# Splitting the 125-partition Sync and Scalar queue transfers into 112-row and 13-row pieces, with their semaphore counts

A Trainium2 kernel in raw Bass, reviewed for correctness before it was run.

## The reference

~~~python
import numpy as np
import jax
import jax.numpy as jnp
def _softmax(x, axis=-1):
    return jax.nn.softmax(x, axis=axis)
def _gelu(x):
    return jax.nn.gelu(x, approximate=True)
def _silu(x):
    return jax.nn.silu(x)
def _sigmoid(x):
    return jax.nn.sigmoid(x)
def _layernorm(x, axis=-1, eps=1e-05):
    m = jnp.mean(x, axis=axis, keepdims=True)
    v = jnp.var(x, axis=axis, keepdims=True)
    return (x - m) / jnp.sqrt(v + eps)
def _scatter_add(tgt, idx, src, axis=0):
    return tgt.at[idx].add(src)
def _segment_sum(src, seg, n):
    return jax.ops.segment_sum(src, seg, n)
kernel_name = 'mk_gnn_ffn_d1_gnn_r8_b538a9'
def setup_inputs(seed: int=0):
    np.random.seed(seed)
    _w = jnp.asarray
    def _rec_inputs():
        import jax
        import jax.numpy as jnp
        _gk = jax.random.key(seed)
        x = -6.415e-05 + 1 * jax.random.normal(jax.random.fold_in(_gk, 1), (2500, 512), jnp.float32)
        src = jax.random.randint(jax.random.fold_in(_gk, 2), (80000,), 0, 2500, jnp.int32)
        dst = jax.random.randint(jax.random.fold_in(_gk, 3), (80000,), 0, 2500, jnp.int32)
        _o = jnp.argsort(dst, stable=True)
        src = src[_o]
        dst = dst[_o]
        return (x, src, dst)
    x, src, dst = _rec_inputs()
    def _L0_gnn_setup():
        import jax, jax.numpy as jnp
        import numpy as np
        N_NODES = 2500
        key = jax.random.key(seed)
        ks = jax.random.split(key, 6)
        d = 512
        E = 80000
        x = jax.random.normal(ks[0], (N_NODES, d), dtype=jnp.float32)
        edge_index = jax.random.randint(ks[1], (2, E), 0, N_NODES, dtype=jnp.int64)
        s = 1.0 / np.sqrt(d)
        W1 = jax.random.uniform(ks[2], (d, d), jnp.float32, -s, s)
        b1 = jax.random.uniform(ks[3], (d,), jnp.float32, -s, s)
        W2 = jax.random.uniform(ks[4], (d, d), jnp.float32, -s, s)
        b2 = jax.random.uniform(ks[5], (d,), jnp.float32, -s, s)
        return {'x': x, 'edge_index': edge_index, 'W1': W1, 'b1': b1, 'W2': W2, 'b2': b2}
    _L0_gnn_all = _L0_gnn_setup()
    _L0_gnn_in = {k: v for k, v in _L0_gnn_all.items() if k in ('W1', 'b1', 'W2', 'b2')}
    del _L0_gnn_all
    def _L0_ffn_setup():
        import jax, jax.numpy as jnp
        import numpy as np
        B, L, D, H, E, K = (8, 1024, 512, 256, 8, 2)
        SCALE = 0.02
        key = jax.random.key(seed)
        ks = jax.random.split(key, 6)
        return {'x': jax.random.normal(ks[0], (B, L, D), dtype=jnp.float32), 'Wg': jax.random.normal(ks[1], (D, E), dtype=jnp.float32) * SCALE, 'W1': jax.random.normal(ks[2], (E, D, H), dtype=jnp.float32) * SCALE, 'b1': jax.random.normal(ks[3], (E, H), dtype=jnp.float32) * SCALE, 'W2': jax.random.normal(ks[4], (E, H, D), dtype=jnp.float32) * SCALE, 'b2': jax.random.normal(ks[5], (E, D), dtype=jnp.float32) * SCALE}
    _L0_ffn_all = _L0_ffn_setup()
    _L0_ffn_in = {k: v for k, v in _L0_ffn_all.items() if k in ('Wg', 'W1', 'b1', 'W2', 'b2')}
    del _L0_ffn_all
    return {'x': x, 'src': src, 'dst': dst, 'L0_gnn_W1': _L0_gnn_in['W1'], 'L0_gnn_b1': _L0_gnn_in['b1'], 'L0_gnn_W2': _L0_gnn_in['W2'], 'L0_gnn_b2': _L0_gnn_in['b2'], 'L0_ffn_Wg': _L0_ffn_in['Wg'], 'L0_ffn_W1': _L0_ffn_in['W1'], 'L0_ffn_b1': _L0_ffn_in['b1'], 'L0_ffn_W2': _L0_ffn_in['W2'], 'L0_ffn_b2': _L0_ffn_in['b2']}
def reference(x, src, dst, L0_gnn_W1, L0_gnn_b1, L0_gnn_W2, L0_gnn_b2, L0_ffn_Wg, L0_ffn_W1, L0_ffn_b1, L0_ffn_W2, L0_ffn_b2):
    import jax
    import jax.numpy as jnp
    def _L0_gnn_ref(x, edge_index, W1, b1, W2, b2):
        import jax, jax.numpy as jnp
        import numpy as np
        N_NODES = 2500
        eps = 0.0
        src, dst = (edge_index[0], edge_index[1])
        agg = jax.ops.segment_sum(x[src], dst, num_segments=N_NODES)
        h = (1.0 + eps) * x + agg
        h = jax.nn.relu(h @ W1 + b1)
        out = h @ W2 + b2
        return out
    def _L0_ffn_ref(x, Wg, W1, b1, W2, b2):
        import jax, jax.numpy as jnp
        import numpy as np
        B, L, D, H, E, K = (8, 1024, 512, 256, 8, 2)
        SCALE = 0.02
        b, l, d = x.shape
        xt = x.reshape(-1, d)
        T = xt.shape[0]
        gate = jax.nn.softmax(xt @ Wg, axis=-1)
        topv, topi = jax.lax.top_k(gate, K)
        topv = topv / (jnp.sum(topv, axis=-1, keepdims=True) + 1e-06)
        scores = jnp.zeros((T, E), dtype=xt.dtype).at[jnp.arange(T)[:, None], topi].set(topv)
        out = jnp.zeros_like(xt)
        for e in range(E):
            h = jax.nn.gelu(xt @ W1[e] + b1[e], approximate=False)
            ye = h @ W2[e] + b2[e]
            out = out + ye * scores[:, e:e + 1]
        return out.reshape(b, l, d)
    edge_index = jnp.stack([src, dst])
    x = x + _L0_gnn_ref(_layernorm(x, axis=-1), edge_index, L0_gnn_W1, L0_gnn_b1, L0_gnn_W2, L0_gnn_b2)
    x = x + _L0_ffn_ref(_layernorm(x, axis=-1)[None], L0_ffn_Wg, L0_ffn_W1, L0_ffn_b1, L0_ffn_W2, L0_ffn_b2)[0]
    return x
_drawn_inputs = setup_inputs
def setup_inputs(seed=0):
    import zlib
    import numpy as np
    out = dict(_drawn_inputs(seed))
    spreads = {}
    factors = {'L0_gnn_b1': 8.0, 'L0_gnn_b2': 3.601, 'L0_ffn_b1': 36.336, 'L0_ffn_b2': 6.562}
    for name, (base, spread) in spreads.items():
        noise = np.random.default_rng([zlib.crc32(name.encode()), seed]).standard_normal(out[name].shape)
        drawn = base * np.exp(spread * noise) if base else spread * noise
        out[name] = jnp.asarray(drawn.astype(out[name].dtype))
    for name, factor in factors.items():
        out[name] = (out[name] * factor).astype(out[name].dtype)
    return out
~~~

## The kernel before

This version passed the check below.

Parts that the change does not touch are left out, as marked.

~~~python
from contextlib import ExitStack
import concourse.bass as bass
from concourse import mybir
F32 = mybir.dt.float32
F32R = mybir.dt.float32r
F16 = mybir.dt.float16
BF16 = mybir.dt.bfloat16
I32 = mybir.dt.int32
U32 = mybir.dt.uint32
ALU = mybir.AluOpType
ACT = mybir.ActivationFunctionType
AX = mybir.AxisListType
N, D, E = 2500, 512, 80000
P = 125
T = N // P
KC = D // 128
CH = 128
NCH = E // CH
CPP = NCH // P
W = 20
NW = N // W
MW = W * T
HW = W // 2
MH = MW // 2
KS = 4
SL = 2 * KS
FULL = 255
ROWS = 640
G = 5
GN = N // G
WG = NW // G
PARTS = 5
WP = WG // PARTS
TP = T // PARTS
LOOK = 3
RING = 4
NE, H, HC = 8, 256, 2
B = 256
NB = (2 * N + NE * (B - 1)) // B
MOST = -(-N // B)
SPREAD = 8
NT = 2 * (NB + 1)
FAR = -1.0e4
EPS = 1e-5
ROUND = 12582912.0
def gnn_moe(nc, x, src, dst, gW1, gb1, gW2, gb2, Wg, eW1, eb1, eW2, eb2, out):
    ctx = ExitStack()
    with ctx:
        def sem(name):
            return ctx.enter_context(nc.semaphore(name))
        def allocator(stack):
            return lambda name, shape, dt: stack.enter_context(nc.sbuf_tensor(name, shape, dt))
        edge_rows = nc.dram_tensor("edge_rows", [ROWS, 2 * CH], F32).ap()
        spans_d = nc.dram_tensor("spans_d", [2, NCH], F32).ap()
        x2_d = nc.dram_tensor("x2_d", [N, D], F32).ap()
        xt_d = nc.dram_tensor("xt_d", [N, D], F32).ap()
        y_d = nc.dram_tensor("y_d", [NB * B, D], F32).ap()
        range_d = nc.dram_tensor("range_d", [1, 2 * NW + 1], I32).ap()
        counts_d = nc.dram_tensor("counts_d", [2, 128, T, N], BF16).ap()
        keep = allocator(ctx)
# ... lines 61 to 101 left out
        sb = allocator(early)
        x_in = sb("x_in", [P, 4, D], F32)
        xn = sb("xn", [P, 2, D], F32)
        stat1 = sb("stat1", [P, T, 6], F32)
# ... lines 106 to 108 left out
        W_raw = sb("W_raw", [128, KC, D], F32)
        dst_i = sb("dst_i", [P, CPP * CH], I32)
        src_i = sb("src_i", [P, CPP * CH], I32)
        edge_a = sb("edge_a", [P, CPP, CH], F32)
        edge_rows_sb = sb("edge_rows_sb", [P, CPP, 2, CH], F32)
        pad_rows = sb("pad_rows", [ROWS - NCH, 2 * CH], F32)
        spans = sb("spans", [P, 2, CPP], F32)
        spans_b = sb("spans_b", [NW, 2, NCH], F32)
        hit = sb("hit", [NW, 2, NCH], F32)
        chunk_up = sb("chunk_up", [NW, NCH], F32)
        chunk_down = sb("chunk_down", [NW, NCH], F32)
        win_lo = sb("win_lo", [NW, 2], F32)
        win_hi = sb("win_hi", [NW, 2], F32)
# ... lines 122 to 134 left out
        h1_lo = sb("h1_lo", [128, KC, GN], F32R)
        x_res = sb("x_res", [P, 2, D], F32)
        x2 = sb("x2", [P, 2, D], F32)
        xt = sb("xt", [P, 4, D], F32)
        ln2 = sb("ln2", [P, 2, 10], F32)
        late.close()
# ... lines 141 to 143 left out
        back = ExitStack()
        x2_back = allocator(back)("x2_back", [P, T, D], F32)
        back.close()
        w_raw = sb("w_raw", [128, 2, 2, KC * H], F32)
# ... lines 148 to 209 left out
        psum = ctx.enter_context(nc.psum_tensor("psum", [128, 8, 512], F32))
        WIN, AGG, SM = 0, 2, 6
        names = (
            "dst_in src_in next_blank next_in x_in_a x_in_b x_in_c x_in_d w1_in w2_in small_in tables spans_ready keys_ready "
            "spans_out spans_in rows_out idx_ready gathered rows_turned rows_used stats_ready std_ready xn_ready xn_hi_ready "
            "xn_lo_ready w_split flaws_ready flaws_done range_ready range_out range_in bounds_step bounds_ready bounds_out bounds_in "
            "gen_cleared gen_turned gen_taken gen_free gen_ready gen_win gen_half gen_split gen_stored gen_saved counts_in rest_in "
# ... lines 217 to 222 left out
            "gelu_ready he_ready down_done y0_taken y1_taken y_out_a y_out_b yb_in_a yb_in_b yb_in_c yb_in_d "
            "x2_back_in bias_done bias_added summed out_a out_b out_c out_d").split()
        S = {n: sem(n) for n in names}
        block = ctx.enter_context(nc.Block())
        x_tiles = x.rearrange("(p t) d -> p t d", t=T)
        x_in_sems = [S["x_in_a"], S["x_in_b"], S["x_in_c"], S["x_in_d"]]
        res_in = [S["res_in_a"], S["res_in_b"]]
        x2_out = [S["x2_out_a"], S["x2_out_b"]]
        ew_in = [S["ew_in_a"], S["ew_in_b"]]
        xg_in = [S["xg_in_a"], S["xg_in_b"]]
        y_out = [S["y_out_a"], S["y_out_b"]]
        yb_in = [S["yb_in_" + c] for c in "abcd"]
        out_done = [S["out_" + c] for c in "abcd"]
        def stepper(eng, s):
            count = [0]
            def step(ins):
                ins.then_inc(s, 1)
                count[0] += 1
                eng.wait_ge(s, count[0])
            return step
        def mlp1_chunks(part):
            return {0: (0, 1), 1: (2, 3)}.get(part, ())
        def mlp2_tiles(part):
            return {3: (0, 1), 4: (2, 3)}.get(part, ())
        @block.sync
        def _(sp):
            sp.dma_start(dst_i[:], dst.rearrange("(p e) -> p e", p=P)).then_inc(S["dst_in"], 16)
            sp.dma_start(src_i[:], src.rearrange("(p e) -> p e", p=P)).then_inc(S["src_in"], 16)
            sp.wait_ge(S["next_blank"], 1)
            row = CPP * CH
            for n, ahead in enumerate((1, FULL)):
                sp.dma_start(dst_next[0:P - 1, n], dst[ahead:ahead + (P - 1) * row].rearrange("(p e) -> p e", e=row))\
                  .then_inc(S["next_in"], 16)
                sp.dma_start(dst_next[P - 1:P, n, 0:row - ahead], dst[ahead + (P - 1) * row:E].rearrange("(o e) -> o e", o=1))\
                  .then_inc(S["next_in"], 16)
            for t in range(T):
                if t == 4:
                    sp.wait_ge(S["spans_ready"], 1)
                    sp.dma_start(spans_d.rearrange("a (p c) -> p a c", p=P), spans[:]).then_inc(S["spans_out"], 16)
                    sp.wait_ge(S["tables"], 1)
                    sp.dma_start(edge_rows[NCH:ROWS, :], pad_rows[:]).then_inc(S["rows_out"], 16)
                    sp.wait_ge(S["keys_ready"], 1)
                    sp.dma_start(edge_rows[0:NCH, :].rearrange("(p c) e -> p (c e)", p=P),
                                 edge_rows_sb[:].rearrange("p c a e -> p (c a e)")).then_inc(S["rows_out"], 16)
                    sp.wait_ge(S["spans_out"], 16)
                    sp.dma_start(spans_b[:], spans_d.rearrange("(o a) c -> o a c", o=1).broadcast_to([NW, 2, NCH])).then_inc(S["spans_in"], 16)
                if t >= 4:
                    sp.wait_ge(S["xn_ready"], t - 3)
                sp.dma_start(x_in[:, t % 4], x_tiles[:, t]).then_inc(x_in_sems[t % 4], 16)
            sp.wait_ge(S["range_ready"], 2)
            sp.dma_start(range_d[:, 2 * NW:], flag_i[:]).then_inc(S["range_out"], 16)
            sp.wait_ge(S["range_out"], 16)
            sp.dma_start(range_row[:, 2 * NW:], range_d[:, 2 * NW:]).then_inc(S["range_in"], 16)
            sp.wait_ge(S["range_in"], 16)
            flag = sp.value_load(range_row[0:1, 2 * NW:], min_val=0, max_val=1)
            with sp.If(flag > 0):
                sp.wait_ge(S["bounds_ready"], 1)
                sp.dma_start(range_d[0, 0:2 * NW].rearrange("(w a) -> w a", a=2), span_i[:]).then_inc(S["bounds_out"], 16)
                sp.wait_ge(S["bounds_out"], 16)
                sp.dma_start(range_row[:, 0:2 * NW], range_d[:, 0:2 * NW]).then_inc(S["bounds_in"], 16)
                sp.wait_ge(S["bounds_in"], 16)
                sp.sem_inc(S["gen_stored"], 1)
                with sp.Fori(0, NW) as w:
                    sp.wait_ge(S["gen_split"], w + 1)
                    for n in range(2):
                        sp.dma_start(counts_d[n, :, :, bass.ds(w * W, W)], gen_counts[:, n]).then_inc(S["gen_saved"], 16)
                    sp.wait_ge(S["gen_saved"], (w + 1) * 32)
                    sp.sem_inc(S["gen_stored"], 1)
            def store(g, tiles):
                for q in tiles:
                    n = 4 * g + q
                    rows = slice(n * P, (n + 1) * P)
                    sp.wait_ge(S["xt_ready"], n + 1)
                    sp.dma_start(x2_d[rows, :], x2[:, q % 2]).then_inc(x2_out[q % 2], 16)
                    sp.dma_start(xt_d[rows, :], xt[:, q]).then_inc(x2_out[q % 2], 16)
            def group_counts(n, g):
                return counts[:, g % 2], counts_d[n, :, :, g * GN:(g + 1) * GN]
            def load_expert(e):
                if e >= 2:
                    sp.wait_ge(S["w_hi_ready"], e - 1)
                    sp.wait_ge(S["w_lo_ready"], e - 1)
                sp.dma_start(w_raw[:, e % 2, 0].rearrange("p (k h) -> p k h", k=KC),
                             eW1[e].rearrange("(k p) h -> p k h", p=128)).then_inc(ew_in[e % 2], 16)
                sp.dma_start(w_raw[:, e % 2, 1].rearrange("p (k h) -> p k h", k=HC),
                             eW2[e].rearrange("(k p) h -> p k h", p=128)).then_inc(ew_in[e % 2], 16)
            for it in range(G + 3):
                if 0 <= it - 3:
                    store(it - 3, (2, 3))
                if it == G + 1:
                    sp.wait_ge(S["agg_done"], G)
                    load_expert(0)
                    load_expert(1)
                if 0 <= it - 2 < G:
                    store(it - 2, (0, 1))
                if it == G + 1:
                    load_expert(2)
                if 0 <= it - 1 < G:
                    with sp.If(flag > 0):
                        sp.wait_ge(S["agg_main"], it)
                        sp.dma_start(*group_counts(1, it - 1)).then_inc(S["rest_in"], 16)
                if it < G:
                    sp.wait_ge(S["counts_ready"], WG * (it + 1))
                    with sp.If(flag > 0):
                        sp.dma_start(*group_counts(0, it)).then_inc(S["counts_in"], 16)
                        sp.wait_ge(S["counts_in"], 16 * (it + 1))
                    sp.sem_inc(S["counts_final"], 1)
            for b in range(2):
                sp.wait_ge(x2_out[b], 32 * 2 * G)
            sp.sem_inc(S["x2_landed"], 1)
            for e in range(3, NE):
                if e == 4:
                    sp.wait_ge(S["gate_done"], T)
                    sp.dma_start(eb1_col[:], eb1.rearrange("e (k p) -> p (e k)", p=128), allow_slow_non_contiguous=True).then_inc(S["eb_in"], 16)
                    sp.dma_start(eb2_sb[:], eb2[:, :]).then_inc(S["eb_in"], 16)
                load_expert(e)
            for k in range(NB):
                if k in (MOST + 1, 2 * MOST + 1):
                    sp.wait_ge(S["w_hi_ready"], NE)
                    sp.wait_ge(S["w_lo_ready"], NE)
                    for n in range(16 * (k // (2 * MOST)), (16, T)[k // (2 * MOST)], 4):
                        sp.dma_start(x2_back[:, n:n + 4], x2_d[n * P:(n + 4) * P, :].rearrange("(n p) d -> p n d", p=P))\
                          .then_inc(S["x2_back_in"], 16)
                sp.wait_ge(S["y0_taken"], k + 2)
                sp.wait_ge(S["y1_taken"], k + 2)
                sp.dma_start(y_d[k * B:(k + 1) * B, :].rearrange("(i p) d -> p i d", p=128), y[:, k % 2]).then_inc(y_out[k % 2], 16)
            for n in range(T):
                sp.wait_ge(S["summed"], n + 1)
                sp.dma_start(out[n * P:(n + 1) * P, :], x2_back[:, n]).then_inc(out_done[n % 4], 16)
            for b in range(4):
                sp.wait_ge(out_done[b], 16 * (T // 4))
        @block.gpsimd
        def _(pool):
            step = stepper(pool, S["pool_step"])
            small = dict(allow_small_or_imprecise_dtypes=True)
            pool.memset(dst_next[:, 0], N)
            pool.memset(dst_next[:, 1], -1).then_inc(S["next_blank"], 1)
            pool.memset(ones[:], 1.0)
            pool.iota(chunk_up[:], pattern=[[1, NCH]], base=1, channel_multiplier=0, **small)
            pool.iota(chunk_down[:], pattern=[[-1, NCH]], base=NCH, channel_multiplier=0, **small)
            pool.iota(win_lo[:], pattern=[[HW, 2]], base=0, channel_multiplier=W, **small)
            pool.iota(win_hi[:], pattern=[[HW, 2]], base=HW - 1, channel_multiplier=W, **small)
            pool.iota(slot_iota[:], pattern=[[1, KS]], base=0, channel_multiplier=0, **small)
            pool.memset(pad_rows[:, 0:CH], FAR)
            pool.memset(pad_rows[:, CH:2 * CH], -1.0).then_inc(S["tables"], 1)
            pool.memset(ident[:], 0.0)
            pool.memset(eps_t[:], EPS)
            pool.iota(iota_e[:], pattern=[[1, NE]], base=0, channel_multiplier=0, **small)
# ... lines 370 to 372 left out
            pool.affine_select(out=ident[:], in_=ident[:], compare_op=ALU.not_equal, fill=1.0, base=0,
                               pattern=[[-1, 128]], channel_multiplier=1)
            pool.affine_select(out=self_row[:], in_=self_row[:], compare_op=ALU.not_equal, fill=1.0, base=127,
                               pattern=[[-1, 255]], channel_multiplier=1000)
            cols = self_cols[:].rearrange("p (w h) -> p w h", w=W)
            pool.affine_select(out=cols, in_=cols, compare_op=ALU.not_equal, fill=1.0, base=0,
                               pattern=[[1, W], [-1, T]], channel_multiplier=0)
            pool.iota(gen_iota[:], pattern=[[1, MW]], base=0, channel_multiplier=0, **small)
            pool.iota(iota_key[:], pattern=[[1, MH], [0, KS]], base=0, channel_multiplier=0, **small)
            pool.iota(iota_lo[:], pattern=[[1, 128], [0, KS]], base=0, channel_multiplier=0, **small)
            pool.iota(win_base[:], pattern=[[MH, 2], [MW, NW]], base=0, channel_multiplier=0, **small).then_inc(S["tables"], 1)
            def low_parts(a, b):
                for t in range(a, b):
                    pool.wait_ge(S["xn_hi_ready"], t + 1)
                    pool.tensor_tensor(xn_lo[:, t], xn[:, t % 2], xn_hi[:, t], ALU.subtract).then_inc(S["xn_lo_ready"], 1)
            low_parts(0, LOOK)
            pool.wait_ge(S["idx_ready"], 1)
            pool.wait_ge(S["rows_out"], 32)
            for k in range(SL):
                pool.indirect_dma_start(out=slot_rows[:, k], out_offset=None, in_=edge_rows[:, :],
                                        in_offset=bass.IndirectOffsetOnAxis(ap=slot_i[:, k // KS, k % KS:k % KS + 1], axis=0),
                                        bounds_check=ROWS - 1).then_inc(S["gathered"], 16)
            low_parts(LOOK, T)
            for n, (hi, lo, s) in enumerate(((W1_hi, W1_lo, S["w1_in"]), (W2_hi, W2_lo, S["w2_in"]))):
                pool.wait_ge(s, 16)
                step(pool.tensor_copy(hi[:], W_raw[:]))
                pool.tensor_tensor(lo[:], W_raw[:], hi[:].bitcast(F32), ALU.subtract).then_inc(S["w_split"], 1)
            def split_low(e):
                pool.wait_ge(ew_in[e % 2], 32 * (e // 2 + 1))
                pool.wait_ge(S["w_hi_ready"], e + 1)
                pool.tensor_tensor(w1_lo[e][:], w_raw[:, e % 2, 0].rearrange("p (k h) -> p k h", k=KC), w1_hi[e][:].bitcast(F32), ALU.subtract)
                pool.tensor_tensor(w2_lo[e][:], w_raw[:, e % 2, 1].rearrange("p (k h) -> p k h", k=HC), w2_hi[e][:].bitcast(F32), ALU.subtract)\
                    .then_inc(S["w_lo_ready"], 1)
            pool.wait_ge(S["small_in"], 48)
            for g in range(G):
                for m in range(KC):
                    pool.wait_ge(S["relu_ready"], 4 * g + m + 1)
                    if m == 0 and g >= 1:
                        pool.wait_ge(S["mlp2_done"], 4 * g)
                    pool.tensor_tensor(h1_lo[:, m], h1[:, m % 2], h1_hi[:, m].bitcast(F32), ALU.subtract)\
                        .then_inc(S["h1_split"], 1)
                for q in range(4):
                    pool.wait_ge(res_in[q % 2], 16 * (2 * g + q // 2 + 1))
                    pool.tensor_tensor(x_res[:, q % 2], x_res[:, q % 2], b2_row[:], ALU.add).then_inc(S["res_sum"], 1)
                    if g == G - 1 and q == 1:
                        split_low(0)
            for e in range(1, 3):
                split_low(e)
            pool.wait_ge(S["x2_landed"], 1)
            pool.wait_ge(S["gate_done"], T)
            pool.iota(iota_128[:], pattern=[[1, 128]], base=0, channel_multiplier=0, **small)
            pool.iota(iota_nt[:], pattern=[[1, NT]], base=0, channel_multiplier=0, **small)
            pool.iota(iota_n[:], pattern=[[0, 2], [1, T]], base=0, channel_multiplier=0, **small)
            pool.iota(iota_p[:], pattern=[[0, 1]], base=0, channel_multiplier=1, **small)
            pool.iota(iota_k[:], pattern=[[1, NB]], base=0, channel_multiplier=0, **small)
            pool.memset(ones16[:], 1.0)
            pool.memset(before[:], 1.0)
            step(pool.memset(goes_on[:], 1.0))
            pool.affine_select(out=before[:], in_=before[:], compare_op=ALU.is_gt, fill=0.0, base=0,
                               pattern=[[1, P]], channel_multiplier=-1)
            pool.affine_select(out=goes_on[:], in_=goes_on[:], compare_op=ALU.is_gt, fill=0.0, base=0,
                               pattern=[[0, NE], [1, T]], channel_multiplier=0).then_inc(S["route_tables"], 1)
            def gather(k):
                if k >= 2:
                    pool.wait_ge(S["x_now_ready"], k - 1)
                for i in range(2):
                    pool.indirect_dma_start(out=xg[:, k % 2, i], out_offset=None, in_=xt_d[:, :],
                                            in_offset=bass.IndirectOffsetOnAxis(ap=token_i[:, 2 * k + i:2 * k + i + 1], axis=0),
                                            bounds_check=N - 1).then_inc(xg_in[k % 2], 16)
# ... lines 442 to 458 left out
        def _(act):
# ... lines 460 to 465 left out
                    act.dma_start(Wg_sb[:], Wg.rearrange("(k p) e -> p k e", p=128)).then_inc(S["small_in"], 16)
                    act.dma_start(b1_col[:], gb1.rearrange("(k p) -> p k", p=128), allow_slow_non_contiguous=True).then_inc(S["small_in"], 16)
                    act.dma_start(b2_row[:], gb2.rearrange("(o n) -> o n", o=1).broadcast_to([P, D])).then_inc(S["small_in"], 16)
                    act.wait_ge(S["tables"], 2)
                    for t in range(T):
                        act.wait_ge(S["stats_ready"], t + 1)
                        act.activation(std1[:, t:t + 1], mv1[:, t, 1:2], ACT.Sqrt, bias=eps_t[0:P, 0:1]).then_inc(S["std_ready"], 1)
                        if t >= 1:
                            act.wait_ge(S["xn_ready"], t)
                            act.activation(xn_hi[:, t - 1], xn[:, (t - 1) % 2], ACT.Copy).then_inc(S["xn_hi_ready"], 1)
                    act.wait_ge(S["xn_ready"], T)
                    act.activation(xn_hi[:, T - 1], xn[:, (T - 1) % 2], ACT.Copy).then_inc(S["xn_hi_ready"], 1)
            act.wait_ge(S["small_in"], 48)
            def load_residual(g, q):
                n = 4 * g + q
                if n >= 2:
                    act.wait_ge(S["x2_ready"], n - 1)
                act.dma_start(x_res[:, q % 2], x[n * P:(n + 1) * P, :]).then_inc(res_in[q % 2], 16)
            def std2s(g, tiles):
                for q in tiles:
                    act.wait_ge(S["x2_ready"], 4 * g + q + 1)
                    act.activation(ln2[:, q % 2, 8:9], ln2[:, q % 2, 7:8], ACT.Sqrt, bias=eps_t[0:P, 0:1])\
                       .then_inc(S["std2_ready"], 1)
                    if q < 2:
                        load_residual(g, q + 2)
            def gate_rows(g, tiles):
                for q in tiles:
                    n = 4 * g + q
                    act.wait_ge(S["xt_turned"], n + 1)
                    if q == 0 and g + 1 < G:
                        act.wait_ge(S["h1_split"], 4 * (g + 2))
                    if q >= 2:
                        act.wait_ge(S["gate_done"], n - 1)
                    act.activation(h1[:, q % 2], psum[:, SM + q % 2, 0:KC * P], ACT.Copy).then_inc(S["xt_T_ready"], 1)
            def split_high(e):
# ... lines 501 to 580 left out
                for m in range(HC):
                    act.wait_ge(S["up_done"], HC * k + m + 1)
                    if k >= 1:
                        act.wait_ge(S["he_ready"], HC * (k - 1) + m + 1)
                    act.activation(he[:, m], psum[:, 2 + m, 0:B], ACT.Gelu, bias=eb1_col[:, bass.ds(expert * HC + m, 1)])\
                       .then_inc(S["gelu_ready"], 1)
                turned_high(k + 1)
                if k + 2 <= NB:
                    take_block(k + 2)
                act.wait_ge(S["down_done"], 2 * k + 2)
                if k >= 2:
                    act.wait_ge(y_out[k % 2], 16 * (k // 2))
                act.activation(y[:, k % 2, 1], psum[:, 5], ACT.Copy).then_inc(S["y1_taken"], 1)
        @block.vector
        def _(dve):
            step = stepper(dve, S["dve_step"])
            key_part, lo_part = edge_rows_sb[:, :, 0], edge_rows_sb[:, :, 1]
            dve.wait_ge(S["dst_in"], 16)
            dst_v = dst_i[:].rearrange("p (c e) -> p c e", c=CPP)
            src_v = src_i[:].rearrange("p (c e) -> p c e", c=CPP)
            dve.tensor_reduce(spans[:, 0], dst_v, AX.X, ALU.min)
            dve.tensor_reduce(spans[:, 1], dst_v, AX.X, ALU.max).then_inc(S["spans_ready"], 1)
            dve.wait_ge(S["src_in"], 16)
            step(dve.tensor_scalar(lo_part, src_v, 1.0 / T, 0.5 / T - 0.5, ALU.mult, ALU.add))
            step(dve.tensor_scalar(lo_part, lo_part, ROUND, ROUND, ALU.add, ALU.subtract))
            step(dve.scalar_tensor_tensor(edge_a[:], lo_part, -float(T), src_v, ALU.mult, ALU.add))
            dve.scalar_tensor_tensor(key_part, dst_v, float(T), edge_a[:], ALU.mult, ALU.add).then_inc(S["keys_ready"], 1)
            def normalise(t):
                dve.wait_ge(x_in_sems[t % 4], 16 * (t // 4 + 1))
                step(dve.bn_stats(stat1[:, t], x_in[:, t % 4]))
                dve.bn_aggr(mv1[:, t], stat1[:, t]).then_inc(S["stats_ready"], 1)
            def normalise_end(t):
                dve.wait_ge(S["std_ready"], t + 1)
                step(dve.reciprocal(rstd1[:, t:t + 1], std1[:, t:t + 1]))
                if t >= 2:
                    dve.wait_ge(S["xn_lo_ready"], t - 1)
                ins = dve.tensor_scalar(xn[:, t % 2], x_in[:, t % 4], mv1[:, t, 0:1], rstd1[:, t:t + 1],
                                        ALU.subtract, ALU.mult)
                ins.then_inc(S["xn_ready"], 1)
            def find_windows():
                dve.wait_ge(S["tables"], 1)
                dve.wait_ge(S["spans_in"], 16)
                for a in range(2):
                    step(dve.tensor_scalar(hit[:, a], spans_b[:, 1], win_lo[:, a:a + 1], None, ALU.is_lt, ALU.add,
                                           accum_out=first[:, a:a + 1]))
                for a in range(2):
# ... lines 627 to 633 left out
                for n, op in enumerate((ALU.is_gt, ALU.is_equal)):
                    step(dve.tensor_tensor(edge_a[:].rearrange("p c e -> p (c e)"), dst_i[:], dst_next[:, n], op))
                    step(dve.tensor_reduce(flaw[:, n + 2:n + 3], edge_a[:], AX.XY, ALU.max))
                step(dve.tensor_reduce(flaw[:, 4:5], flaw[:, 0:4], AX.X, ALU.add))
# ... lines 638 to 658 left out
            with dve.If(flag > 0):
# ... lines 660 to 662 left out
                for n, places in enumerate((chunk_down, chunk_up)):
                    bounds(dve.tensor_tensor(hit[:, 1], hit[:, 0], places[:], ALU.mult))
                    bounds(dve.tensor_reduce(whole[:, n:n + 1], hit[:, 1], AX.X, ALU.max))
                bounds(dve.tensor_scalar(whole[:, 0:1], whole[:, 0:1], -1.0, float(NCH), ALU.mult, ALU.add))
                bounds(dve.tensor_copy(span_i[:, 0:1], whole[:, 0:1]))
                dve.scalar_tensor_tensor(span_i[:, 1:2], whole[:, 0:1], 1.0, whole[:, 1:2], ALU.add, ALU.max)\
# ... lines 669 to 674 left out
                for n, (table, j) in enumerate((table, j) for table in (key_all, lo_all) for j in range(CPP)):
                    place = table[:, 0:NCH].rearrange("p (c j) -> p j c", j=CPP)[:, j]
                    dve.tensor_copy(place, psum[:, AGG + n // 4, 128 * (n % 4):128 * (n % 4) + P]).then_inc(S["gen_taken"], 1)
                dve.wait_ge(S["gen_taken"], 2 * CPP)
                visit = dve.alloc_register("dve_visit")
                dve.reg_mov(visit, 0)
                with dve.Fori(0, NW) as w:
                    start = dve.value_load(range_row[0:1, bass.ds(w * 2, 1)], min_val=0, max_val=NCH)
                    end = dve.value_load(range_row[0:1, bass.ds(w * 2 + 1, 1)], min_val=1, max_val=NCH + 1)
                    with dve.Fori(start, end) as c:
                        n = dve.snap(visit, min_val=0, max_val=NW * NCH)
                        dve.wait_ge(S["gen_free"], n + 1)
                        dve.tensor_scalar(gen_key[:], gen_iota[:], win_base[:, 0, bass.ds(w, 1)], key_all[:, bass.ds(c, 1)],
# ... lines 688 to 702 left out
                    ins = dve.tensor_tensor(hot[:, w % RING],
                                            iota[:].rearrange("p (a n) k -> p a n k", a=1).broadcast_to([128, 2, width, KS]),
                                            value[:, w].rearrange("p (a n k) -> p a n k", a=2, n=1)
                                            .broadcast_to([128, 2, width, KS]), ALU.is_equal)
                ins.then_inc(S["hot_ready"], 1)
            def split_sums(g):
                if g == 0:
                    dve.wait_ge(S["w_split"], 2)
                for c in range(KC):
                    dve.wait_ge(S["hT_hi_ready"], 4 * g + c + 1)
                    dve.tensor_tensor(hT_lo[:, c], psum[:, AGG + c, 0:GN], hT_hi[:, c].bitcast(F32), ALU.subtract)\
                       .then_inc(S["hT_ready"], 1)
            def residual(g, q):
                n = 4 * g + q
                dve.wait_ge(S["mlp2_done"], n + 1)
                dve.wait_ge(S["res_sum"], n + 1)
                if n >= 2:
                    dve.wait_ge(x2_out[q % 2], 32 * (2 * g + q // 2))
                step(dve.tensor_tensor(x2[:, q % 2], psum[0:P, SM + q % 2, :], x_res[:, q % 2], ALU.add))
                step(dve.bn_stats(ln2[:, q % 2, 0:6], x2[:, q % 2]))
                dve.bn_aggr(ln2[:, q % 2, 6:8], ln2[:, q % 2, 0:6]).then_inc(S["x2_ready"], 1)
            def residual_end(g, q):
                n = 4 * g + q
                dve.wait_ge(S["std2_ready"], n + 1)
                if g >= 1:
                    dve.wait_ge(S["xt_turned"], n - 3)
                step(dve.reciprocal(ln2[:, q % 2, 9:10], ln2[:, q % 2, 8:9]))
                dve.tensor_scalar(xt[:, q], x2[:, q % 2], ln2[:, q % 2, 6:7], ln2[:, q % 2, 9:10],
                                  ALU.subtract, ALU.mult).then_inc(S["xt_ready"], 1)
            def gate_take(g, tiles):
                for q in tiles:
                    n = 4 * g + q
                    dve.wait_ge(S["gate_done"], n + 1)
                    dve.tensor_copy(logits[:, n], psum[0:P, SM + q % 2, 0:NE]).then_inc(S["gate_taken"], 1)
                for q in tiles:
# ... lines 738 to 843 left out
            def turned_low(k):
                for i in range(2):
                    dve.wait_ge(S["xT_hi_ready"], 2 * k + i + 1)
                    part = slice(i * 128, (i + 1) * 128)
                    dve.tensor_tensor(xT_lo[:, :, part], psum[:, i].rearrange("p (c n) -> p c n", c=KC),
                                      xT_hi[:, :, part].bitcast(F32), ALU.subtract).then_inc(S["xT_ready"], 1)
            turned_low(0)
            dve.sem_inc(S["y0_taken"], 1)
            for k in range(NB):
                for m in range(HC):
                    dve.wait_ge(S["gelu_ready"], HC * k + m + 1)
                    if k >= 1:
                        dve.wait_ge(S["down_done"], 2 * k)
                    step(dve.tensor_copy(he_hi[:, m], he[:, m]))
                    dve.tensor_tensor(he_lo[:, m], he[:, m], he_hi[:, m].bitcast(F32), ALU.subtract).then_inc(S["he_ready"], 1)
                turned_low(k + 1)
                dve.wait_ge(S["down_done"], 2 * k + 1)
                if k >= 2:
                    dve.wait_ge(y_out[k % 2], 16 * (k // 2))
                dve.tensor_copy(y[:, k % 2, 0], psum[:, 4]).then_inc(S["y0_taken"], 1)
            def add_bias(n):
                dve.wait_ge(S["bias_done"], n + 1)
                dve.tensor_tensor(x2_back[:, n], x2_back[:, n], psum[0:P, 1 + n % 4, :], ALU.add).then_inc(S["bias_added"], 1)
            dve.wait_ge(S["x2_back_in"], 16 * (T // 4))
            for n in range(4):
                add_bias(n)
            for n in range(T):
                row = x2_back[:, n]
                dve.wait_ge(S["bias_added"], n + 1)
                dve.wait_ge(yb_in[n % 4], 32 * (n // 4 + 1))
                step(dve.scalar_tensor_tensor(row, y_back[:, n % 4, 0], share[:, 0, n:n + 1], row, ALU.mult, ALU.add))
                dve.scalar_tensor_tensor(row, y_back[:, n % 4, 1], share[:, 1, n:n + 1], row, ALU.mult, ALU.add)\
                   .then_inc(S["summed"], 1)
                if n + 4 < T:
                    add_bias(n + 4)
        @block.tensor
        def _(pe):
            mm = pe.matmul
            pe.wait_ge(S["tables"], 2)
            pe.wait_ge(S["gathered"], 16 * SL)
            for k in range(SL):
# ... lines 885 to 892 left out
            with pe.If(flag > 0):
                pe.wait_ge(S["rows_used"], SL)
                for n, (v, j) in enumerate((v, j) for v in range(2) for j in range(CPP)):
                    ins = pe.transpose(psum[:, AGG + n // 4, 128 * (n % 4):128 * (n % 4) + P], edge_rows_sb[:, j, v], ident[0:P, 0:P])
                ins.then_inc(S["gen_turned"], 1)
                pe.sem_inc(S["gen_free"], 1)
# ... lines 899 to 902 left out
                with pe.Fori(0, NW) as w:
                    start = pe.value_load(range_row[0:1, bass.ds(w * 2, 1)], min_val=0, max_val=NCH)
                    end = pe.value_load(range_row[0:1, bass.ds(w * 2 + 1, 1)], min_val=1, max_val=NCH + 1)
                    pe.wait_ge(S["gen_stored"], w + 1)
                    mm(bank, self_row[:, bass.ds(w * -1 + 127, 128)], self_cols[:], start=True, stop=False)
                    with pe.Fori(start, end) as c:
                        n = pe.snap(visit, min_val=0, max_val=NW * NCH)
                        pe.wait_ge(S["gen_ready"], n + 1)
                        mm(bank, gen_lo[:], gen_key[:], start=False, stop=False).then_inc(S["gen_free"], 1)
# ... lines 912 to 949 left out
            def mlp1(g, m):
# ... lines 951 to 955 left out
                elif g >= 1:
                    pe.wait_ge(S["x2_ready"], 4 * g + m - 1)
                cols = slice(m * 128, (m + 1) * 128)
                trio = [(W1_hi, hT_hi), (W1_lo, hT_hi), (W1_hi, hT_lo)]
                for k in range(KC):
# ... lines 961 to 964 left out
            def mlp2(g, q):
# ... lines 966 to 970 left out
                elif g >= 1:
                    pe.wait_ge(S["gate_taken"], 4 * (g - 1) + q + 3)
                rows = slice(q * P, (q + 1) * P)
                trio = [(h1_hi, W2_hi), (h1_hi, W2_lo), (h1_lo, W2_hi)]
                for k in range(KC):
                    for n, (h_, w_) in enumerate(trio):
                        ins = mm(psum[0:P, SM + q % 2, :], h_[:, k, rows], w_[:, k], start=(k == 0 and n == 0),
                                 stop=(k == KC - 1 and n == 2))
                ins.then_inc(S["mlp2_done"], 1)
            def gate_turn(g, tiles):
                for q in tiles:
# ... lines 982 to 989 left out
                    for c in range(KC):
                        ins = pe.transpose(psum[:, SM + q % 2, c * P:(c + 1) * P], xt[:, q, c * 128:(c + 1) * 128], ident[0:P, 0:P])
                    ins.then_inc(S["xt_turned"], 1)
            def gate(g, tiles):
# ... lines 994 to 1050 left out
            for e in range(NE):
                end = pe.value_load(end_i[0:1, e:e + 1], min_val=1, max_val=NB)
                pe.wait_ge(S["w_lo_ready"], e + 1)
                with pe.Fori(start, end) as k:
                    pe.wait_ge(S["xT_ready"], k * 2 + 2)
                    trio = [(w1_hi, xT_hi), (w1_lo, xT_hi), (w1_hi, xT_lo)]
                    for m in range(HC):
                        cols = slice(m * 128, (m + 1) * 128)
                        for c in range(KC):
                            for i, (w_, x_) in enumerate(trio):
# ... lines 1061 to 1093 left out
_INS = ["x", "src", "dst", "L0_gnn_W1", "L0_gnn_b1", "L0_gnn_W2", "L0_gnn_b2",
        "L0_ffn_Wg", "L0_ffn_W1", "L0_ffn_b1", "L0_ffn_W2", "L0_ffn_b2"]
def kernel(**inputs):
# ... lines 1097 to 1101 left out
    for name in _INS:
        a = _np.ascontiguousarray(inputs[name])
        arrays[f"in_{name}"] = a
        args.append(nc.dram_tensor(f"in_{name}", a.shape, mybir.dt.from_np(a.dtype), kind="ExternalInput").ap())
    args.append(nc.dram_tensor("out_x", (N, D), F32, kind="ExternalOutput").ap())
# ... lines 1107 to 1110 left out
~~~

## The change

On the Sync and Scalar queues a DMA is spread over the largest number of engines, up to 16, that divides its outermost dimension, so a 125-partition transfer runs on only five. The change cuts the large 125-row loads and stores at row 112, so that one piece uses sixteen engines and the remainder thirteen. Edge indices, edge rows, node tiles, residual tiles, the stored `x2` and `xt` tiles, the reload of `x2` and the final output are all cut this way. Every wait on their completion semaphores is rescaled for the extra increments.

~~~diff
--- before.py
+++ after.py
@@ -39,8 +39,9 @@
 NB = (2 * N + NE * (B - 1)) // B
 MOST = -(-N // B)
 SPREAD = 8
 NT = 2 * (NB + 1)
+CUTS = (slice(0, 112), slice(112, P))
 FAR = -1.0e4
 EPS = 1e-5
 ROUND = 12582912.0
 def gnn_moe(nc, x, src, dst, gW1, gb1, gW2, gb2, Wg, eW1, eb1, eW2, eb2, out):
@@ -245,10 +246,12 @@
         def mlp2_tiles(part):
             return {3: (0, 1), 4: (2, 3)}.get(part, ())
         @block.sync
         def _(sp):
-            sp.dma_start(dst_i[:], dst.rearrange("(p e) -> p e", p=P)).then_inc(S["dst_in"], 16)
-            sp.dma_start(src_i[:], src.rearrange("(p e) -> p e", p=P)).then_inc(S["src_in"], 16)
+            for cut in CUTS:
+                sp.dma_start(dst_i[cut], dst.rearrange("(p e) -> p e", p=P)[cut]).then_inc(S["dst_in"], 16)
+            for cut in CUTS:
+                sp.dma_start(src_i[cut], src.rearrange("(p e) -> p e", p=P)[cut]).then_inc(S["src_in"], 16)
             sp.wait_ge(S["next_blank"], 1)
             row = CPP * CH
             for n, ahead in enumerate((1, FULL)):
                 sp.dma_start(dst_next[0:P - 1, n], dst[ahead:ahead + (P - 1) * row].rearrange("(p e) -> p e", e=row))\
@@ -261,15 +264,17 @@
                     sp.dma_start(spans_d.rearrange("a (p c) -> p a c", p=P), spans[:]).then_inc(S["spans_out"], 16)
                     sp.wait_ge(S["tables"], 1)
                     sp.dma_start(edge_rows[NCH:ROWS, :], pad_rows[:]).then_inc(S["rows_out"], 16)
                     sp.wait_ge(S["keys_ready"], 1)
-                    sp.dma_start(edge_rows[0:NCH, :].rearrange("(p c) e -> p (c e)", p=P),
-                                 edge_rows_sb[:].rearrange("p c a e -> p (c a e)")).then_inc(S["rows_out"], 16)
+                    for cut in CUTS:
+                        sp.dma_start(edge_rows[0:NCH, :].rearrange("(p c) e -> p (c e)", p=P)[cut],
+                                     edge_rows_sb[cut].rearrange("p c a e -> p (c a e)")).then_inc(S["rows_out"], 16)
                     sp.wait_ge(S["spans_out"], 16)
                     sp.dma_start(spans_b[:], spans_d.rearrange("(o a) c -> o a c", o=1).broadcast_to([NW, 2, NCH])).then_inc(S["spans_in"], 16)
                 if t >= 4:
                     sp.wait_ge(S["xn_ready"], t - 3)
-                sp.dma_start(x_in[:, t % 4], x_tiles[:, t]).then_inc(x_in_sems[t % 4], 16)
+                for cut in CUTS:
+                    sp.dma_start(x_in[cut, t % 4], x_tiles[cut, t]).then_inc(x_in_sems[t % 4], 16)
             sp.wait_ge(S["range_ready"], 2)
             sp.dma_start(range_d[:, 2 * NW:], flag_i[:]).then_inc(S["range_out"], 16)
             sp.wait_ge(S["range_out"], 16)
             sp.dma_start(range_row[:, 2 * NW:], range_d[:, 2 * NW:]).then_inc(S["range_in"], 16)
@@ -292,10 +297,11 @@
                 for q in tiles:
                     n = 4 * g + q
                     rows = slice(n * P, (n + 1) * P)
                     sp.wait_ge(S["xt_ready"], n + 1)
-                    sp.dma_start(x2_d[rows, :], x2[:, q % 2]).then_inc(x2_out[q % 2], 16)
-                    sp.dma_start(xt_d[rows, :], xt[:, q]).then_inc(x2_out[q % 2], 16)
+                    for cut in CUTS:
+                        sp.dma_start(x2_d[rows, :][cut], x2[cut, q % 2]).then_inc(x2_out[q % 2], 16)
+                        sp.dma_start(xt_d[rows, :][cut], xt[cut, q]).then_inc(x2_out[q % 2], 16)
             def group_counts(n, g):
                 return counts[:, g % 2], counts_d[n, :, :, g * GN:(g + 1) * GN]
             def load_expert(e):
                 if e >= 2:
@@ -326,9 +332,9 @@
                         sp.dma_start(*group_counts(0, it)).then_inc(S["counts_in"], 16)
                         sp.wait_ge(S["counts_in"], 16 * (it + 1))
                     sp.sem_inc(S["counts_final"], 1)
             for b in range(2):
-                sp.wait_ge(x2_out[b], 32 * 2 * G)
+                sp.wait_ge(x2_out[b], 64 * 2 * G)
             sp.sem_inc(S["x2_landed"], 1)
             for e in range(3, NE):
                 if e == 4:
                     sp.wait_ge(S["gate_done"], T)
@@ -339,18 +345,20 @@
                 if k in (MOST + 1, 2 * MOST + 1):
                     sp.wait_ge(S["w_hi_ready"], NE)
                     sp.wait_ge(S["w_lo_ready"], NE)
                     for n in range(16 * (k // (2 * MOST)), (16, T)[k // (2 * MOST)], 4):
-                        sp.dma_start(x2_back[:, n:n + 4], x2_d[n * P:(n + 4) * P, :].rearrange("(n p) d -> p n d", p=P))\
-                          .then_inc(S["x2_back_in"], 16)
+                        for cut in CUTS:
+                            sp.dma_start(x2_back[cut, n:n + 4], x2_d[n * P:(n + 4) * P, :].rearrange("(n p) d -> p n d", p=P)[cut])\
+                              .then_inc(S["x2_back_in"], 16)
                 sp.wait_ge(S["y0_taken"], k + 2)
                 sp.wait_ge(S["y1_taken"], k + 2)
                 sp.dma_start(y_d[k * B:(k + 1) * B, :].rearrange("(i p) d -> p i d", p=128), y[:, k % 2]).then_inc(y_out[k % 2], 16)
             for n in range(T):
                 sp.wait_ge(S["summed"], n + 1)
-                sp.dma_start(out[n * P:(n + 1) * P, :], x2_back[:, n]).then_inc(out_done[n % 4], 16)
+                for cut in CUTS:
+                    sp.dma_start(out[n * P:(n + 1) * P, :][cut], x2_back[cut, n]).then_inc(out_done[n % 4], 16)
             for b in range(4):
-                sp.wait_ge(out_done[b], 16 * (T // 4))
+                sp.wait_ge(out_done[b], 32 * (T // 4))
         @block.gpsimd
         def _(pool):
             step = stepper(pool, S["pool_step"])
             small = dict(allow_small_or_imprecise_dtypes=True)
@@ -386,9 +394,9 @@
                     pool.wait_ge(S["xn_hi_ready"], t + 1)
                     pool.tensor_tensor(xn_lo[:, t], xn[:, t % 2], xn_hi[:, t], ALU.subtract).then_inc(S["xn_lo_ready"], 1)
             low_parts(0, LOOK)
             pool.wait_ge(S["idx_ready"], 1)
-            pool.wait_ge(S["rows_out"], 32)
+            pool.wait_ge(S["rows_out"], 48)
             for k in range(SL):
                 pool.indirect_dma_start(out=slot_rows[:, k], out_offset=None, in_=edge_rows[:, :],
                                         in_offset=bass.IndirectOffsetOnAxis(ap=slot_i[:, k // KS, k % KS:k % KS + 1], axis=0),
                                         bounds_check=ROWS - 1).then_inc(S["gathered"], 16)
@@ -411,9 +419,9 @@
                         pool.wait_ge(S["mlp2_done"], 4 * g)
                     pool.tensor_tensor(h1_lo[:, m], h1[:, m % 2], h1_hi[:, m].bitcast(F32), ALU.subtract)\
                         .then_inc(S["h1_split"], 1)
                 for q in range(4):
-                    pool.wait_ge(res_in[q % 2], 16 * (2 * g + q // 2 + 1))
+                    pool.wait_ge(res_in[q % 2], 32 * (2 * g + q // 2 + 1))
                     pool.tensor_tensor(x_res[:, q % 2], x_res[:, q % 2], b2_row[:], ALU.add).then_inc(S["res_sum"], 1)
                     if g == G - 1 and q == 1:
                         split_low(0)
             for e in range(1, 3):
@@ -479,9 +487,10 @@
             def load_residual(g, q):
                 n = 4 * g + q
                 if n >= 2:
                     act.wait_ge(S["x2_ready"], n - 1)
-                act.dma_start(x_res[:, q % 2], x[n * P:(n + 1) * P, :]).then_inc(res_in[q % 2], 16)
+                for cut in CUTS:
+                    act.dma_start(x_res[cut, q % 2], x[n * P:(n + 1) * P, :][cut]).then_inc(res_in[q % 2], 16)
             def std2s(g, tiles):
                 for q in tiles:
                     act.wait_ge(S["x2_ready"], 4 * g + q + 1)
                     act.activation(ln2[:, q % 2, 8:9], ln2[:, q % 2, 7:8], ACT.Sqrt, bias=eps_t[0:P, 0:1])\
@@ -594,20 +603,20 @@
         @block.vector
         def _(dve):
             step = stepper(dve, S["dve_step"])
             key_part, lo_part = edge_rows_sb[:, :, 0], edge_rows_sb[:, :, 1]
-            dve.wait_ge(S["dst_in"], 16)
+            dve.wait_ge(S["dst_in"], 32)
             dst_v = dst_i[:].rearrange("p (c e) -> p c e", c=CPP)
             src_v = src_i[:].rearrange("p (c e) -> p c e", c=CPP)
             dve.tensor_reduce(spans[:, 0], dst_v, AX.X, ALU.min)
             dve.tensor_reduce(spans[:, 1], dst_v, AX.X, ALU.max).then_inc(S["spans_ready"], 1)
-            dve.wait_ge(S["src_in"], 16)
+            dve.wait_ge(S["src_in"], 32)
             step(dve.tensor_scalar(lo_part, src_v, 1.0 / T, 0.5 / T - 0.5, ALU.mult, ALU.add))
             step(dve.tensor_scalar(lo_part, lo_part, ROUND, ROUND, ALU.add, ALU.subtract))
             step(dve.scalar_tensor_tensor(edge_a[:], lo_part, -float(T), src_v, ALU.mult, ALU.add))
             dve.scalar_tensor_tensor(key_part, dst_v, float(T), edge_a[:], ALU.mult, ALU.add).then_inc(S["keys_ready"], 1)
             def normalise(t):
-                dve.wait_ge(x_in_sems[t % 4], 16 * (t // 4 + 1))
+                dve.wait_ge(x_in_sems[t % 4], 32 * (t // 4 + 1))
                 step(dve.bn_stats(stat1[:, t], x_in[:, t % 4]))
                 dve.bn_aggr(mv1[:, t], stat1[:, t]).then_inc(S["stats_ready"], 1)
             def normalise_end(t):
                 dve.wait_ge(S["std_ready"], t + 1)
@@ -716,9 +725,9 @@
                 n = 4 * g + q
                 dve.wait_ge(S["mlp2_done"], n + 1)
                 dve.wait_ge(S["res_sum"], n + 1)
                 if n >= 2:
-                    dve.wait_ge(x2_out[q % 2], 32 * (2 * g + q // 2))
+                    dve.wait_ge(x2_out[q % 2], 64 * (2 * g + q // 2))
                 step(dve.tensor_tensor(x2[:, q % 2], psum[0:P, SM + q % 2, :], x_res[:, q % 2], ALU.add))
                 step(dve.bn_stats(ln2[:, q % 2, 0:6], x2[:, q % 2]))
                 dve.bn_aggr(ln2[:, q % 2, 6:8], ln2[:, q % 2, 0:6]).then_inc(S["x2_ready"], 1)
             def residual_end(g, q):
@@ -863,9 +872,9 @@
                 dve.tensor_copy(y[:, k % 2, 0], psum[:, 4]).then_inc(S["y0_taken"], 1)
             def add_bias(n):
                 dve.wait_ge(S["bias_done"], n + 1)
                 dve.tensor_tensor(x2_back[:, n], x2_back[:, n], psum[0:P, 1 + n % 4, :], ALU.add).then_inc(S["bias_added"], 1)
-            dve.wait_ge(S["x2_back_in"], 16 * (T // 4))
+            dve.wait_ge(S["x2_back_in"], 32 * (T // 4))
             for n in range(4):
                 add_bias(n)
             for n in range(T):
                 row = x2_back[:, n]
~~~

## The check

The check is the build for the chip, then a run in the instruction-level simulator with its race detector on. The run must end, and the outputs must be finite and agree with the reference within bounds. The ways it can end:

A. it passes
B. a data race: two accesses to the same memory (SBUF, PSUM or DRAM) that nothing orders, a PSUM bank conflict among them
C. a semaphore race: a wait that different increments can meet, or an increment or clear that is not ordered with a wait and can change what the wait sees
D. deadlock or hang: instructions wait on each other for ever, whether the build finds the cycle, the simulator stops, or the run times out
E. NaN or inf turns up in an output or on the way
F. wrong values: finite, but they differ from the reference by more than the check allows
G. a read of memory that was never written or still holds another tile's data, or an access out of bounds
H. the build refuses the kernel: no space, an operand or instruction that the hardware rules do not allow, or a check of the builder such as low-precision accumulation
I. the chip stops the program with an error

## The review, before the run

The change adds DMAs and rescales waits. The main risks are a wait left at the old count, a piece that misses rows, and a shared semaphore that a wait can meet too early.

**Coverage.** `CUTS = (slice(0, 112), slice(112, P))` with P = 125 covers rows 0–111 and 112–124, with no gap or overlap. Both sides of each DMA take the same `cut`, so shapes agree. `x2_d[rows, :][cut]` and `out[n * P:(n + 1) * P, :][cut]` slice an already offset block of 125 rows. `edge_rows_sb[cut].rearrange("p c a e -> p (c a e)")` merges contiguous dims, as before. Starting at partition 112 touches only DMAs, and `dst_next[P - 1:P, ...]` already starts a DMA at partition 124.

**`dst_in`, `src_in`.** Two DMAs of 16 each, and Vector waits for 32. Nothing else increments them in the shown code.

**`rows_out`.** The pad rows give 16 and the two pieces 32, total 48. Pool waits for 48 before the indirect gathers.

**`x_in_*`.** Each tile adds 32. The wait `32 * (t // 4 + 1)` is right for five tiles per semaphore. The load of tile t into slot `t % 4` first waits `xn_ready >= t - 3`, which follows Vector's wait on tile t-4. Only one tile per semaphore is in flight, so a later tile cannot fill an earlier count. The Trainium skill's DMA page warns about two DMAs in flight on one semaphore. Here the wait is always for the sum of everything in flight.

**`x2_out`.** `store` now issues four DMAs per tile, 64. Vector waits `64 * (2 * g + q // 2)`, the number of earlier tiles of that parity. For n = 6 (g = 1, q = 2) that is 3 tiles (0, 2, 4), or 192. The store of n needs `xt_ready`, which follows that wait, so two tiles of one parity never overlap in flight. The wait also protects `xt[:, q]`, last stored for tile n-4. The final wait is 64·2·5 = 640, against 10 tiles × 64 = 640. `x2_landed` therefore still covers the token gathers and the `x2_d` reload.

**`res_in`.** Two DMAs per tile on the Scalar queue, 32. Pool waits `32 * (2 * g + q // 2 + 1)`. `load_residual` waits `x2_ready >= n - 1`, which comes after tile n-2 was added into `x2`. Both the buffer and the semaphore are free by then.

**`x2_back_in`.** MOST = 10 and NB = 27, so k = 11 loads n = 0, 4, 8, 12 and k = 21 loads n = 16. Ten DMAs give 160. Vector waits 32·5 = 160 once, before any `add_bias`. The waits on `w_hi_ready` and `w_lo_ready` that free the overlaid `w_raw` bytes still come first.

**`out_done`.** Five tiles per semaphore × 32 = 160, and the closing wait is `32 * (T // 4)` = 160.

**Left unsplit, counts unchanged.** `next_in`, `spans_out`, `y_out`, `yb_in` and the counts transfers keep their DMAs and waits.

**Deadlock.** No new waits are added, and every raised threshold equals the increments issued before it. The Sync queue keeps its order, so no new cycle appears.

**Races.** The two pieces write disjoint partitions or disjoint DRAM rows, so nothing needs to order them against each other. The instructions that read them wait for both.

**Numerics, initialisation.** Arithmetic is untouched. All 125 rows of each buffer are still written before use.

**Least trusted place.** The omitted Scalar, Vector and PE sections could hold another wait on one of these semaphores, most plausibly `x2_out` or `x2_back_in` where later buffers overlay earlier ones. A stale smaller threshold there would be met early and show as a race. The visible users all fit: overlay safety goes, among other counts, through `x2_landed`, `agg_done` and the `w_*_ready` counts, none of which changed. Omitted parts are also untouched by a change that updates every visible user consistently.

Chances: A 90%, B 3%, C 2%, D 1%, E 0.5%, F 1%, G 0.5%, H 1.5%, I 0.5%.

Forecast: A

## The result

The version passed the check. It also gave the right result on a Trainium2 chip.

## Which parts matter

Each of these was run through the same check:

- the change without its part at lines 265 to 297 (from `sp.dma_start(edge_rows[0:NCH, :].rearrange("(p c) e -> p (c e)", p=P),`) of the kernel before: deadlocked ("DeadlockException: Deadlock detected! / simulate(): machine quiescent with 67 timeline(s) still parked — deadlock: /   core 0 I-1054: parked on SemWait { wait: SyncWait { sync_type: semaphore, id: 121, ant_name: Some("stats_ready"), wait_mode: sem_ge_imm, wait_value: Some(1), wait_reg: None }, receive_overhead_ns: 8 }")
- the change without its part at lines 330 to 352 (from `sp.wait_ge(x2_out[b], 32 * 2 * G)`) of the kernel before: failed with a data race ("RaceCondition: Single-core race (core 0) / WRITE(token_part) without proper synchronization with prior op READ(x2) that updates x2_out_a to 592, but this WRITE only waited on x2_out_a >= 576. The prior op is SDMA packets on HWDGE queue of SP (qSPDynamicHW) engines 0,1,2,3,4,5,6,7,8,9,10,11,12,13,14,15 (#133 on engine 0). / Prior Instruction I-344 :  SP DMACopy wait:S[xt_ready]>=19 out=[dt.float32@x2_d_set+1152000:[[512, 112], [1, 512]]] in=[dt.float32@x2_set:[[1024, 112], [1, 512]]] queue=qSPDynamicHW mode=Copy oob_is_err=True cce_op=AluOpType.bypass sin")

## Why

The change holds because each split transfer and each printed wait on its semaphore were rescaled together, and each of these waits asks for the full sum issued so far. The run of the whole change decides this. The two runs with a part left out show what the halves do apart.

**`x_in_*`.** A tile now gives 32, through `for cut in CUTS:` around the load, and Vector waits `32 * (t // 4 + 1)`. The run without the part at lines 265 to 297 kept the single load, and so 16 per tile, against the raised wait.

- In code order Sync loads tiles 0 to 3, one per semaphore. At `t == 4` it waits for `S["xn_ready"]` at 1 before it loads tile 4.
- Vector's `normalise(0)` waits for `x_in_a` at 32 before the `bn_aggr` that raises `stats_ready`. Its `xn_ready` increment comes in `normalise_end`, which waits for `std_ready`.
- Scalar waits for `stats_ready` at 1 before the Sqrt that raises `std_ready`.

The second 16 on `x_in_a` could come only from Sync's load of tile 4, so the circle closes. The tool printed one of 67 parked timelines, the one on `stats_ready` at 1. The rest of the circle is counted from the code. The same run also left `rows_out` at 32 against Pool's 48, and the stores on `x2_out` at 32 a tile against Vector's 64, both of which would starve by count as well.

**`x2_out`.** `store` issues four DMAs per tile, so 64. Vector waits `64 * (2 * g + q // 2)`, and Sync closes with `64 * 2 * G`, or 640, for ten tiles of one parity.

The run without the part at lines 330 to 352 kept the split stores but left the closing wait at 32·2·5 = 320. It failed with a race: a write of `token_part` against a read of `x2` that takes `x2_out_a` to 592.

The numbers fit tile 18. The message has `xt_ready` at 19 and DRAM offset 1152000, which is row 2250 = 18·125. The strongest earlier wait is Vector's for g = 4, q = 2, which is 64·9 = 576, and the first 112-row piece takes the count to 592. A closing wait of 320 adds nothing beyond 576, so the last stores on that semaphore could still be reading `x2` when the write of `token_part` came. At 640 `x2_landed` comes only after every store has landed, and the whole change passed.

**`x2_back_in` and `out_done`.** Five reloads of two pieces give 160 against `32 * (T // 4)` = 160. Five output tiles per semaphore at 32 each give 160 against 160. The second run also left these stores and reloads unsplit. By count the reload would then reach 80 against Vector's 160 and stall, but the race was what the tool reported. That stall was not run by itself.

**`dst_in`, `src_in`, `rows_out`, `res_in`.** The increments are 32, 32, 48 and 32 per tile, and the waits match. Vector's old wait of 16 on `dst_in` could be met before both pieces had landed. Not run.

**The pieces.** Rows 0–111 and 112–124 do not overlap and leave no gap, so the two DMAs need no order between them. The reader waits for both.

**Not settled.** No run removed the edge-index loads or the residual loads alone. Nothing shows whether the `flag > 0` branches ran with these inputs. No timing is shown, so the gain in speed is open. The race message does list sixteen engines for the 112-partition piece.

## On a chip

A simulator pass leaves open how the increments of two pieces in flight on one semaphore interleave on silicon; the Trainium skill's DMA page says only the full count means that all data has landed, and by the code the changed waits ask for the full sum issued. The version also gave the right result on a Trainium2 chip. Whether the split is faster rests on nothing shown.

## The review in hindsight

The forecast was right. The deciding step was to count increments against waits per semaphore and to show that "two tiles of one parity never overlap in flight", followed by the sum 64·2·5 = 640 for the closing wait. Both runs with a part left out failed on semaphores that the review had counted: `x_in_*` with too few increments, and `x2_out` with too low a final wait.

The review named as least trusted a stale smaller threshold in the omitted sections, on `x2_out` or `x2_back_in` "where later buffers overlay earlier ones", which "would be met early and show as a race". That is how the run with the closing `x2_out` wait left at its old value failed, though that wait stands in the printed Sync section. The overlay is `token_part` on `x2`, as the tool message shows. The review credited `x2_landed` with covering the token gathers and the `x2_d` reload and also with overlay safety. The run confirms the overlay part.

## What to carry to other kernels

When one DMA is split into several on the same semaphore, recount every increment and every wait on it, the closing waits included. A raised wait without the split can starve, as the `x_in` run showed, and a split with an old wait can let a later overlaid buffer be written while the store still reads, as the `x2_out` run showed. Where DMAs on one semaphore can be in flight together, check that each wait asks for their full sum, and that no later DMA in flight with them can raise the same semaphore before that wait is met, since a smaller or mixed count does not say which bytes have landed.
